# A change to a kernel

A Trainium2 kernel in Tile. Each change is traced through the code before it is run; then its result is given, and at the end why.

## The kernel

This version passes the check below.

~~~python
from contextlib import ExitStack
import concourse.bass as bass
import concourse.tile as tile
from concourse import mybir
from concourse.masks import make_identity, make_upper_triangular
from concourse._compat import with_exitstack
F32 = mybir.dt.float32
AF = mybir.ActivationFunctionType
ALU = mybir.AluOpType
AX = mybir.AxisListType
PSUM = bass.MemoryType.PSUM
P = 128
D = 512
KC = D // P
H = 16
DK = 64
DV = 128
M = 64
HG = 4
NG = H // HG
NQ = 4
FF = 2048
NFB = FF // P
NPB = NFB // 2
NSET = NFB // 4
HD = D // 2
TQ = 2 * P
EPS = 1e-5
CLAMP = 32.0
@with_exitstack
def gated_slot_attention_ffn_kernel(
    ctx: ExitStack,
    tc: tile.TileContext,
    x: bass.AP,
    wq: bass.AP,
    wk: bass.AP,
    wv: bass.AP,
    wg: bass.AP,
    ws: bass.AP,
    wo: bass.AP,
    gnw: bass.AP,
    w1: bass.AP,
    w2: bass.AP,
    w3: bass.AP,
    had: bass.AP,
    out: bass.AP,
):
    nc = tc.nc
    B, T, _ = x.shape
    NCB = T // P
    NCH = B * NCB
    of = out.rearrange("b t d -> (b t) d")
    NBLK = NCB // 4
    const = ctx.enter_context(tc.tile_pool(name="const", bufs=1))
    small = ctx.enter_context(tc.tile_pool(name="small", bufs=4))
    ident = const.tile([P, P], F32, name="ident")
    make_identity(nc, ident)
    causal = const.tile([P, P], F32, name="causal")
    make_upper_triangular(nc, causal, val=1.0, diag=True)
    mhalf = const.tile([P, 2 * NQ], F32, name="mhalf")
    nc.gpsimd.memset(mhalf, -0.5)
    gn = const.tile([P, 1], F32, name="gn")
    nc.sync.dma_start(out=gn, in_=gnw.rearrange("(p o) -> p o", o=1))
    causal4 = const.tile([P, NQ, P], F32, name="causal4")
    for i in range(NQ):
        nc.gpsimd.tensor_copy(causal4[:, i, :], causal)
    causal_b = causal4.rearrange("p (o q) t -> p o q t", o=1).to_broadcast([P, 2, NQ, P])
    def row_stats(src):
        st = small.tile([P, 6], F32, name="st")
        nc.vector.bn_stats(st, src)
        mv = small.tile([P, 2], F32, name="mv")
        nc.vector.bn_aggr(mv, st)
        rs = small.tile([P, 1], F32, name="lrs")
        nc.gpsimd.tensor_scalar(rs, mv[:, 1:2], 1.0, EPS, ALU.mult, ALU.add)
        nc.gpsimd.tensor_tensor(rs, rs, mhalf[:, 0:1], ALU.pow)
        return mv[:, 0:1], rs
    def normalize(t, stats):
        nc.vector.tensor_scalar(t, t, *stats, ALU.subtract, ALU.mult)
    LEFT = {1: 0, 2: 1, 3: 6, 4: 2, 5: 3, 6: 4, 7: 5}
    RIGHT = {1: 0, 2: 1, 3: 2, 4: 6, 5: 3, 6: 4, 7: 5}
    SUM = {1: "c1", 6: "c1", 7: "c1", 4: "c1", 5: "c2", 3: "c2", 2: "c3"}
    dram = ctx.enter_context(tc.tile_pool(name="dram", bufs=1, space=bass.MemoryType.DRAM))
    w2s = [dram.tile([P, 7, HD], F32, name=f"w2s{hb}") for hb in range(NPB)]
    w13s = [dram.tile([P, 7, 7, 2, P], F32, name=f"w13s{p}") for p in range(NSET)]
    fxd = [dram.tile([P, 7, 7, 2 * P], F32, name=f"fxd{j}") for j in range(NBLK)]
    yb = dram.tile([P, 7, 2, 2, 2 * P], F32, name="yb")
    yd = [dram.tile([P, D], F32, name=f"yd{n}") for n in range(NCH)]
    with ExitStack() as att:
        wp = att.enter_context(tc.tile_pool(name="wp", bufs=1))
        xp = att.enter_context(tc.tile_pool(name="xp", bufs=2))
        yp = att.enter_context(tc.tile_pool(name="yp", bufs=8))
        wpo = att.enter_context(tc.tile_pool(name="wpo", bufs=1))
        keep = att.enter_context(tc.tile_pool(name="keep", bufs=1))
        c2 = att.enter_context(tc.tile_pool(name="c2", bufs=2))
        c1 = att.enter_context(tc.tile_pool(name="c1", bufs=1))
        hp = att.enter_context(tc.tile_pool(name="hp", bufs=1))
        pps = att.enter_context(tc.tile_pool(name="pps", bufs=1, space=PSUM))
        pch = att.enter_context(tc.tile_pool(name="pch", bufs=1, space=PSUM))
        ps = [pps.tile([P, 2, 512], F32, name=f"ps{i}") for i in range(2)]
        def bank(at, width=P):
            return ps[at // 2][:, at % 2].rearrange("p (i t) -> p i t", t=width)
        def banks(at, width=P):
            return ps[at // 2].rearrange("p b (i t) -> p b i t", t=width)
        def flat(at):
            return ps[at // 2].rearrange("p b (i t) -> p (b i) t", t=P)
        hk = keep.tile([P, NQ, M], F32, name="hk")
        hv = keep.tile([P, NQ, DV], F32, name="hv")
        zc = keep.tile([1, NQ, P], F32, name="zc")
        xd = [dram.tile([P, 7, 2, P], F32, name=f"xd{n}") for n in range(NCB)]
        PAIRS = [(i, j, slice(j * DK, (j + 1) * DK)) for i in range(NQ) for j in range(2)]
        OPENS = (1, 2, 5)
        class Weights:
            def __init__(self, name, parts, raw=None, pool=wp):
                width = sum(p[1] for p in parts)
                self.t = pool.tile([P, 7, 2, width], F32, name=name)
                self.low = c1.tile([P, 2, width], F32, name="low", tag="low")
                self.raw = raw
                at = 0
                for src, n in parts:
                    for (i, j), dst in (
                        ((0, 0), self.t[:, 0]), ((0, 1), self.t[:, 1]), ((1, 1), self.t[:, 2]), ((1, 0), self.low),
                    ):
                        nc.sync.dma_start(
                            out=dst[:, :, at : at + n],
                            in_=src(j)[:, i * n : (i + 1) * n].rearrange("(c p) f -> p c f", p=P),
                        )
                    at += n
            def sums(self, k):
                t, low = self.t, self.low
                if k == 0:
                    if self.raw is not None:
                        self.raw(t[:, 0:3])
                        self.raw(low)
                    nc.vector.tensor_tensor(t[:, 3], low, t[:, 2], ALU.add)
                elif k == 1:
                    nc.vector.tensor_tensor(t[:, 5], t[:, 0], low, ALU.subtract)
                elif k == 2:
                    nc.vector.tensor_tensor(t[:, 4], t[:, 3], t[:, 0], ALU.subtract)
                else:
                    nc.vector.tensor_tensor(t[:, 6], t[:, 1], t[:, 4], ALU.subtract)
        def rows_of(src, g, width):
            return lambda j: src[j * HD : (j + 1) * HD, g * width : (g + 1) * width]
        def load_qks(g):
            return Weights("wqks", [(rows_of(a, g, HG * DK), P) for a in (wq, wk, ws)])
        def load_vg(g):
            return Weights("wvg", [(rows_of(a, g, HG * DV), HD) for a in (wv, wg)])
        def load_o(g):
            def scaled(a):
                nc.gpsimd.tensor_scalar(a, a, gn, 0.5, ALU.mult, ALU.mult)
            at = g * HG * DV
            return Weights("wo_", [(lambda j: wo[at + 2 * j * DV : at + (2 * j + 2) * DV, :], HD)], scaled, wpo)
        def right_factor(dst, tp):
            nc.scalar.copy(dst[:, 0:2].rearrange("p s c t -> p (s c) t"), tp[:, 0:4])
            nc.scalar.copy(dst[:, 2], tp[:, 6:8])
            b12 = tp[:, 4:6]
            nc.vector.tensor_tensor(dst[:, 3], b12, dst[:, 0], ALU.subtract)
            nc.vector.tensor_tensor(dst[:, 5], dst[:, 2], b12, ALU.subtract)
            nc.gpsimd.tensor_tensor(dst[:, 4], dst[:, 2], dst[:, 3], ALU.subtract)
            nc.gpsimd.tensor_tensor(dst[:, 6], dst[:, 1], dst[:, 4], ALU.subtract)
        class Unit:
            def __init__(self, width, multiply):
                self.multiply, self.kept = multiply, {}
                for c in ("c1", "c2", "c3"):
                    t = pch.tile([P, 512], F32, name=c, tag=c, bufs=2 if c == "c1" else 1)
                    setattr(self, c, t[:, 0:width])
            def sum(self, k):
                return getattr(self, SUM[k])
            def product(self, k):
                self.multiply(self.sum(k), k)
            def into(self, t, k):
                s = self.sum(k)
                if k in (1, 5, 6):
                    width = s.shape[1]
                    self.kept[k] = c1.tile([P, 512], F32, name=f"kept{k}")[:, 0:width]
                    nc.scalar.copy(self.kept[k], s)
                elif k == 4:
                    nc.scalar.copy(t[:, 2], s)
                else:
                    to, other = {2: (0, 1), 7: (3, 5), 3: (1, 6)}[k]
                    nc.vector.tensor_tensor(t[:, to], s, self.kept[other], ALU.add)
        class Step:
            def __init__(self, g, n):
                self.g, self.n, self.first, self.final = g, n, n == 0, n == NCB - 1
            def load_x(self):
                self.xb = xp.tile([P, 7, 2, P], F32, name="xb")
                if self.g:
                    nc.sync.dma_start(out=self.xb, in_=xd[self.n])
                    return
                self.xin = []
                for b in range(2):
                    t = yp.tile([P, D], F32, name="xin", tag="rows")
                    nc.sync.dma_start(out=t, in_=x[b, self.n * P : (self.n + 1) * P, :])
                    self.xin.append(t)
            def make_x(self):
                if self.g:
                    return
                tp = flat(0)
                for b in range(2):
                    for c in range(KC):
                        nc.tensor.transpose(tp[:, b * KC + c, :], self.xin[b][:, c * P : (c + 1) * P], ident)
                right_factor(self.xb, tp)
                nc.sync.dma_start(out=xd[self.n], in_=self.xb)
            def q(self, k):
                if k == 1:
                    self.t1 = c1.tile([P, NQ, 3 * P], F32, name="t1")
                    self.uq = Unit(3 * P, self.multiply_q)
                self.uq.product(k)
                self.uq.into(self.t1, k)
            def multiply_q(self, out, k):
                wt = w["qks"].t
                for c in range(2):
                    xk, wk_ = self.xb[:, RIGHT[k], c, :], wt[:, LEFT[k], c, :]
                    for i in range(3):
                        a, b = (wk_[:, i * P : (i + 1) * P], xk) if i < 2 else (xk, wk_[:, 2 * P :])
                        nc.tensor.matmul(
                            out[:, i * P : (i + 1) * P], lhsT=a, rhs=b,
                            start=(k in OPENS and c == 0 and i == 0), stop=(c == 1), skip_group_check=True,
                        )
            def exp_s(self):
                self.e = c2.tile([P, NQ, P], F32, name="e")
                if self.first:
                    self.e2 = self.e
                else:
                    self.e2 = c1.tile([P, NQ, P], F32, name="e2")
                nc.vector.tensor_scalar(self.e2, self.t1[:, :, 2 * P :], -CLAMP, CLAMP, ALU.max, ALU.min)
                nc.scalar.activation(self.e, self.e2, AF.Exp)
                if not self.first:
                    nc.scalar.activation(self.e2, self.e2, AF.Exp)
                    nc.gpsimd.tensor_tensor(self.e2[0:1], self.e2[0:1], zc, ALU.add)
            def v(self, k):
                if k == 1:
                    self.t2 = c2.tile([P, NQ, 512], F32, name="t2")
                    self.uv = Unit(512, self.multiply_v)
                self.uv.product(k)
                if k != 3:
                    self.uv.into(self.t2, k)
            def multiply_v(self, out, k):
                for c in range(2):
                    nc.tensor.matmul(
                        out, lhsT=self.xb[:, RIGHT[k], c, :], rhs=w["vg"].t[:, LEFT[k], c, :],
                        start=(k in OPENS and c == 0), stop=(c == 1), skip_group_check=True,
                    )
            def value(self, i, j):
                return self.t2[:, i, j * DV : (j + 1) * DV]
            def tanh(self):
                self.th = c1.tile([P, NQ, HD], F32, name="th", tag="big")
                nc.scalar.activation(self.th, self.t2[:, :, HD:], AF.Tanh, scale=0.5)
            def silu(self):
                gate = self.t2[:, :, HD:]
                nc.vector.scalar_tensor_tensor(gate, self.th, 1.0, gate, ALU.add, ALU.mult)
            def k_e_transposed(self):
                tp = flat(2)
                for i in range(NQ):
                    nc.tensor.transpose(tp[:, i, :], self.t1[:, i, P : 2 * P], ident)
                for i in range(NQ):
                    nc.tensor.transpose(tp[:, NQ + i, :], self.e[:, i, :], ident)
                self.ke = c1.tile([P, 2 * NQ, P], F32, name="ke")
                nc.scalar.copy(self.ke, tp)
            def running_sum(self):
                nc.tensor.matmul(bank(0), lhsT=causal, rhs=self.e2, start=True, stop=True)
                z = c1.tile([P, NQ, P], F32, name="z")
                nc.scalar.copy(z, bank(0))
                self.z = z
                if not self.final:
                    nc.sync.dma_start(out=zc, in_=z[P - 1 : P])
                self.iz = c1.tile([P, NQ, P], F32, name="iz")
                self.reciprocal(0)
            def reciprocal(self, half):
                h = slice(2 * half, 2 * half + 2)
                nc.vector.reciprocal(self.iz[:, h], self.z[:, h])
            def scores(self):
                aa, pn = banks(2), banks(0, M)
                q, k = self.t1[:, :, 0:P], self.t1[:, :, P : 2 * P]
                for i, j, h in PAIRS:
                    nc.tensor.matmul(aa[:, j, i], lhsT=k[h, i], rhs=q[h, i], start=True, stop=True)
                if not self.first:
                    for i, j, h in PAIRS:
                        nc.tensor.matmul(
                            pn[:, j, i], lhsT=q[h, i], rhs=hk[h, i, :],
                            start=(i == 0), stop=False, skip_group_check=True,
                        )
                self.a1 = c1.tile([P, 2, NQ, P], F32, name="a1", tag="a")
                nc.vector.tensor_tensor(self.a1, aa, causal_b, ALU.mult)
            def slots(self):
                pn = banks(0, M)
                for i, j, _ in PAIRS:
                    for th in (slice(0, DK), slice(DK, P)):
                        nc.tensor.matmul(
                            pn[th, j, i], lhsT=self.a1[:, j, i, th], rhs=self.e[:, i, j * M : (j + 1) * M],
                            start=self.first, stop=True, skip_group_check=True,
                        )
                if not self.final:
                    pk = bank(2, M)
                    for i, j, h in PAIRS:
                        nc.tensor.matmul(
                            pk[h, i], lhsT=self.ke[:, i, h], rhs=self.e[:, i, h], start=True, stop=True,
                        )
                    if self.first:
                        nc.scalar.copy(hk, pk[:, 0:NQ])
                    else:
                        nc.vector.tensor_tensor(hk, hk, pk[:, 0:NQ], ALU.add)
                self.r = r = c1.tile([P, NQ, 2 * M], F32, name="r")
                nc.vector.tensor_tensor(
                    r.rearrange("p q (j m) -> p j q m", j=2), pn[:, :, 0:NQ],
                    self.iz.rearrange("p q (j m) -> p j q m", j=2), ALU.mult,
                )
                self.r8 = r.rearrange("p q (j m) -> p (q j) m", j=2)
                mx = small.tile([P, 2 * NQ], F32, name="mx")
                nc.vector.tensor_reduce(mx, self.r8, AX.X, ALU.max)
                mxb = mx.rearrange("p (h o) -> p h o", o=1).to_broadcast([P, 2 * NQ, M])
                nc.vector.tensor_tensor(self.r8, self.r8, mxb, ALU.subtract)
                nc.scalar.activation(r, r, AF.Exp, scale=DK**-0.5)
            def softmax_sum(self):
                self.sm = small.tile([P, 2 * NQ], F32, name="sm")
                nc.vector.tensor_reduce(self.sm, self.r8, AX.X, ALU.add)
                nc.vector.reciprocal(self.sm, self.sm)
                nc.gpsimd.tensor_tensor(self.r, self.r, self.iz, ALU.mult)
            def softmax_end(self):
                smb = self.sm.rearrange("p (h o) -> p h o", o=1).to_broadcast([P, 2 * NQ, M])
                nc.vector.tensor_tensor(self.r8, self.r8, smb, ALU.mult)
            def r_transposed(self):
                for i in range(NQ):
                    nc.tensor.transpose(bank(0)[:, i, :], self.r[:, i, :], ident)
                self.rT = c1.tile([P, NQ, P], F32, name="rT")
                nc.scalar.copy(self.rT, bank(0))
            def scores2(self):
                aa, po = banks(2), banks(0)
                for i, j, h in PAIRS:
                    nc.tensor.matmul(
                        aa[:, j, i], lhsT=self.ke[h, NQ + i, :], rhs=self.rT[h, i, :], start=True, stop=True,
                    )
                if not self.first:
                    for i, j, h in PAIRS:
                        nc.tensor.matmul(
                            po[:, j, i], lhsT=self.rT[h, i, :], rhs=hv[h, i, :],
                            start=(i == 0), stop=False, skip_group_check=True,
                        )
                self.a2 = c1.tile([P, 2, NQ, P], F32, name="a2", tag="a")
                nc.vector.tensor_tensor(self.a2, aa, causal_b, ALU.mult)
            def values(self):
                po, pv = banks(0), bank(2)
                for i, j, _ in PAIRS:
                    for th in (slice(0, DK), slice(DK, P)):
                        nc.tensor.matmul(
                            po[th, j, i], lhsT=self.a2[:, j, i, th], rhs=self.value(i, j),
                            start=self.first, stop=True, skip_group_check=True,
                        )
                if not self.final:
                    for i, j, h in PAIRS:
                        nc.tensor.matmul(
                            pv[h, i], lhsT=self.e[:, i, h], rhs=self.value(i, j), start=True, stop=True,
                        )
                sq = c1.tile([P, 2, NQ, DV], F32, name="sq", tag="big")
                nc.scalar.activation(sq, po, AF.Square)
                self.gj = self.t2[:, :, HD:].rearrange("p q (j d) -> p j q d", d=DV)
                nc.vector.tensor_tensor(self.gj, po, self.gj, ALU.mult)
                if not self.final:
                    if self.first:
                        nc.scalar.copy(hv, pv)
                    else:
                        nc.vector.tensor_tensor(hv, hv, pv, ALU.add)
                ss = small.tile([P, 2 * NQ], F32, name="ss")
                nc.vector.tensor_reduce(ss, sq.rearrange("p j q d -> p (j q) d"), AX.X, ALU.add)
                nc.gpsimd.tensor_scalar(ss, ss, 1.0 / DV, EPS, ALU.mult, ALU.add)
                nc.gpsimd.tensor_tensor(ss, ss, mhalf, ALU.pow)
                ssb = ss.rearrange("p (j q o) -> p j q o", j=2, o=1).to_broadcast([P, 2, NQ, DV])
                nc.gpsimd.tensor_tensor(self.gj, self.gj, ssb, ALU.mult)
            def load_rows(self):
                self.rows = []
                for b in range(2):
                    t = yp.tile([P, D], F32, name="rows", tag="rows")
                    n = self.n
                    nc.sync.dma_start(out=t, in_=yd[b * NCB + n] if self.g else x[b, n * P : (n + 1) * P, :])
                    self.rows.append(t)
            def o_transposed(self):
                tp = flat(2)
                for b in range(2):
                    for i in range(2):
                        for j in range(2):
                            at = HD + j * DV
                            nc.tensor.transpose(
                                tp[:, b * 4 + i * 2 + j, :], self.t2[:, 2 * i + b, at : at + DV], ident
                            )
                self.ob = c1.tile([P, 7, 2, P], F32, name="ob")
                right_factor(self.ob, tp)
            def o(self, k):
                if k == 1:
                    self.uo = Unit(HD, self.multiply_o)
                self.uo.product(k)
                to = {1: (0, 0), 2: (0, 0), 5: (1, 1), 6: (0, 1), 3: (0, 1), 7: (1, 1), 4: (1, 0)}[k]
                y_ = self.rows[to[1]][:, to[0] * HD : (to[0] + 1) * HD]
                nc.vector.tensor_tensor(y_, self.uo.sum(k), y_, ALU.add)
            def multiply_o(self, out, k):
                for c in range(2):
                    nc.tensor.matmul(
                        out, lhsT=self.ob[:, RIGHT[k], c, :], rhs=w["o"].t[:, LEFT[k], c, :],
                        start=(k in OPENS and c == 0), stop=(c == 1), skip_group_check=True,
                    )
            def row_stats(self):
                if self.g == NG - 1:
                    self.stats = [row_stats(t) for t in self.rows]
            def store_rows(self):
                for b in range(2):
                    if self.g == NG - 1:
                        normalize(self.rows[b], self.stats[b])
                    nc.sync.dma_start(out=yd[b * NCB + self.n], in_=self.rows[b])
        hm = hp.tile([P, P], F32, name="hm")
        nc.sync.dma_start(out=hm, in_=had)
        def load_row(src, at):
            t = yp.tile([P, D], F32, name="raw", tag="rows")
            nc.sync.dma_start(out=t, in_=src[at * P : (at + 1) * P])
            return t
        def first_sums(eng, dst, a11, a12, a21, a22):
            eng.tensor_tensor(dst[:, 0], a21, a22, ALU.add)
            eng.tensor_tensor(dst[:, 2], a11, a21, ALU.subtract)
            eng.tensor_tensor(dst[:, 1], dst[:, 0], a11, ALU.subtract)
            eng.tensor_tensor(dst[:, 3], a12, dst[:, 1], ALU.subtract)
        def second_sums(eng, dst, b11, b12, b21, b22):
            eng.tensor_tensor(dst[0], b12, b11, ALU.subtract)
            eng.tensor_tensor(dst[2], b22, b12, ALU.subtract)
            eng.tensor_tensor(dst[1], b22, dst[0], ALU.subtract)
            eng.tensor_tensor(dst[3], b21, dst[1], ALU.subtract)
        def up_weights():
            todo = [(p, i, half) for p in range(NSET) for i in range(2) for half in range(2)]
            def load(p, i, half):
                return [load_row((w1, w3)[i], p + NSET * (2 * half + q)) for q in range(2)]
            def inner(d, src, at, n):
                t = hp.tile([P, 4, 2, P], F32, name="inner", tag="h3", bufs=4)[:, :, 0:n]
                first_sums(nc.vector, t, *(src(r, c) for r in range(2) for c in range(2)))
                o = d[:, at : at + n].rearrange("p m k t -> p k m t")
                for c in range(2):
                    nc.sync.dma_start(out=o[:, c], in_=src(0, c))
                nc.sync.dma_start(out=o[:, 2], in_=src(1, 1))
                for k in range(4):
                    nc.sync.dma_start(out=o[:, 3 + k], in_=t[:, k])
            def inners(d, wt, outer):
                inner(d, lambda r, c: wt[:, 0, r, :, c], 0, 2)
                yield
                inner(d, lambda r, c: wt[:, 1, r, 1:2, c], 2, 1)
                yield
                inner(d, lambda r, c: outer[:, 0:2, r, c], 3, 2)
                yield
                inner(d, lambda r, c: outer[:, 2:4, r, c], 5, 2)
            raws, rest = load(*todo[0]), iter(())
            both = hp.tile([P, 2, 2, 2, 2, 2, P], F32, name="both", tag="h1")
            for n, (p, i, half) in enumerate(todo):
                next(rest, None)
                yield
                wt = both[:, n // 2 % 2]
                tp = ps[1].rearrange("p q (c t) -> p q c t", t=P)
                for q in range(2):
                    for c in range(KC):
                        nc.tensor.transpose(tp[:, q, c], raws[q][:, c * P : (c + 1) * P], ident)
                nc.scalar.copy(wt[:, half].rearrange("p i a b t -> p i (a b) t"), tp)
                next(rest, None)
                yield
                next(rest, None)
                if half:
                    outer = hp.tile([P, 4, 2, 2, P], F32, name="outer", tag="h2")
                    first_sums(nc.vector, outer, *(wt[:, r, :, c] for r in range(2) for c in range(2)))
                    rest = inners(w13s[p][:, :, :, i], wt, outer)
                yield
                if n + 1 < len(todo):
                    raws = load(*todo[n + 1])
                yield
            for _ in rest:
                yield
        def down_weights():
            for pair in ((0, 2), (1, 3)):
                wh = hp.tile([P, 2, NFB, P], F32, name="wh", tag="h1")
                t0 = None
                def product(n):
                    nc.tensor.matmul(bank(0), lhsT=hm, rhs=t0, start=True, stop=True)
                    nc.scalar.copy(wh[:, n // 4, n % 4 * 4 : n % 4 * 4 + 4], bank(0))
                def load(n):
                    t = yp.tile([P, D], F32, name="raw", tag="rows")
                    at = n % 4 * D
                    nc.sync.dma_start(out=t, in_=w2[pair[n // 4] * P : (pair[n // 4] + 1) * P, at : at + D])
                    return t
                raw = load(0)
                for n in range(8):
                    if n:
                        product(n - 1)
                    yield
                    for c in range(4):
                        nc.tensor.transpose(bank(2)[:, c, :], raw[:, c * P : (c + 1) * P], ident)
                    t0 = hp.tile([P, 4, P], F32, name="t0", tag="h3", bufs=4)
                    nc.scalar.copy(t0, bank(2))
                    yield
                    yield
                    if n < 7:
                        raw = load(n + 1)
                    yield
                product(7)
                for i in range(2):
                    ping = hp.tile([P, NFB, P], F32, name="ping", tag="h2")
                    for s in range(4):
                        src, dst = (wh[:, i], ping) if s % 2 == 0 else (ping, wh[:, i])
                        a = src.rearrange("p (a two s) d -> p a two s d", two=2, s=1 << s)
                        o = dst.rearrange("p (a two s) d -> p a two s d", two=2, s=1 << s)
                        nc.vector.tensor_tensor(o[:, :, 0], a[:, :, 0], a[:, :, 1], ALU.add)
                        nc.vector.tensor_tensor(o[:, :, 1], a[:, :, 0], a[:, :, 1], ALU.subtract)
                        yield
                j = pair[0] * P
                for hb in range(NPB):
                    b11, b21, b12, b22 = (wh[:, i, hb + h * NPB] for i in range(2) for h in range(2))
                    t = hp.tile([P, 4, P], F32, name="t", tag="h3", bufs=4)
                    nc.vector.tensor_tensor(t[:, 0], b12, b11, ALU.subtract)
                    nc.gpsimd.tensor_tensor(t[:, 2], b22, b12, ALU.subtract)
                    nc.vector.tensor_tensor(t[:, 1], b22, t[:, 0], ALU.subtract)
                    nc.gpsimd.tensor_tensor(t[:, 3], b21, t[:, 1], ALU.subtract)
                    o = w2s[hb][:, :, j : j + P]
                    for at, b in enumerate((b11, b21, b22)):
                        nc.sync.dma_start(out=o[:, at], in_=b)
                    nc.sync.dma_start(out=o[:, 3:7], in_=t)
                    if hb % 2:
                        yield
        def rows_transposed(step):
            n = step.n
            if n % 4 == 0:
                y["T"] = hp.tile([P, KC, 2, 2, TQ], F32, name="yT", tag="h1")
            tp = flat(0)
            for b in range(2):
                for c in range(KC):
                    nc.tensor.transpose(tp[:, b * KC + c, :], step.rows[b][:, c * P : (c + 1) * P], ident)
            at = n % 2 * P
            for b in range(2):
                nc.scalar.copy(y["T"][:, :, b, n % 4 // 2, at : at + P], tp[:, b * KC : (b + 1) * KC])
        def block(j):
            b11, b12, b21, b22 = (y["T"][:, 2 * r : 2 * r + 2, c] for r in range(2) for c in range(2))
            def tile_(name):
                return hp.tile([P, 2, 2, TQ], F32, name=name, tag="h3", bufs=4)
            halves = hp.tile([P, 2, 4, TQ], F32, name="halves", tag="h2")
            made = []
            def inner(m, src):
                t = halves[:, len(made) % 2]
                made.append(m)
                second_sums(nc.vector, [t[:, k] for k in range(4)], *(src[:, r, c] for r in range(2) for c in range(2)))
                o = fxd[j][:, m]
                nc.sync.dma_start(out=o[:, 0:2], in_=src[:, :, 0])
                nc.sync.dma_start(out=o[:, 2], in_=src[:, 1, 1])
                nc.sync.dma_start(out=o[:, 3:7], in_=t)
            t1, t2, t3, t4 = (tile_(f"y{k}") for k in (1, 2, 3, 4))
            second_sums(nc.gpsimd, (t1, t2, t3, t4), b11, b12, b21, b22)
            for m, src in enumerate((b11, b21, b22, t1, t2, t3, t4)):
                if m == 3:
                    yield
                inner(m, src)
                yield
        def work():
            for _ in range(4):
                yield
            yield from up_weights()
            while not y["second"]:
                yield
            yield from down_weights()
        y = {"second": False}
        pieces = [work()]
        steps = [Step(g, n) for g in range(NG) for n in range(NCB)]
        w, nw = {}, {}
        def run(new, now, before, old):
            def do(step, name, *args):
                if step is not None:
                    getattr(step, name)(*args)
            g = now.g if now is not None else NG
            last = now is not None and now.final and g + 1 < NG
            o_last = old is not None and old.final and old.g + 1 < NG
            opens = now is not None and now.first
            o_opens = o_last or now is steps[0]
            if opens:
                w["qks"] = nw.pop("qks")
            do(now, "q", 1)
            do(old, "o", 3)
            if new is not steps[1]:
                do(new, "load_x")
            do(old, "o", 6)
            do(now, "q", 5)
            do(old, "o", 7)
            do(new, "make_x")
            y["second"] = new is not None and new.g > 0
            next(pieces[0], None)
            if opens:
                nw["vg"].sums(0)
            do(now, "q", 2)
            do(old, "o", 4)
            if o_last:
                nw["o"] = load_o(old.g + 1)
            do(old, "row_stats")
            next(pieces[0], None)
            if opens:
                nw["vg"].sums(1)
            do(now, "q", 6)
            if opens:
                nw["vg"].sums(2)
            do(now, "q", 3)
            next(pieces[0], None)
            do(old, "store_rows")
            do(before, "r_transposed")
            do(now, "q", 7)
            do(before, "scores2")
            if opens:
                nw["vg"].sums(3)
            do(now, "q", 4)
            if last:
                nw["qks"] = load_qks(g + 1)
            do(now, "exp_s")
            if opens:
                w["vg"] = nw.pop("vg")
            do(now, "v", 1)
            do(before, "load_rows")
            do(before, "values")
            do(now, "v", 5)
            if o_opens:
                nw["o"].sums(0)
            do(now, "running_sum")
            do(now, "v", 2)
            if o_opens:
                nw["o"].sums(1)
            do(now, "k_e_transposed")
            do(now, "v", 6)
            if last:
                nw["qks"].sums(0)
            do(now, "scores")
            do(now, "reciprocal", 1)
            do(now, "v", 7)
            if o_opens:
                nw["o"].sums(2)
            do(now, "slots")
            do(now, "v", 3)
            if now is not None:
                now.uv.into(now.t2, 3)
            do(now, "softmax_sum")
            do(before, "o_transposed")
            do(now, "softmax_end")
            do(now, "v", 4)
            if last:
                nw["vg"] = load_vg(g + 1)
                nw["qks"].sums(1)
            do(now, "tanh")
            if o_opens:
                nw["o"].sums(3)
            if before is not None and before.first:
                w["o"] = nw.pop("o")
            do(before, "o", 1)
            if last:
                nw["qks"].sums(2)
            do(before, "o", 5)
            do(now, "silu")
            do(before, "o", 2)
            if last:
                nw["qks"].sums(3)
            next(pieces[0], None)
            if old is not None and old.g == NG - 1 and old.n < NCB - 4:
                rows_transposed(old)
                if old.n % 4 == 3:
                    pieces[0] = block(old.n // 4)
        with tc.manual_schedule(
            engines={mybir.EngineType.PE, mybir.EngineType.DVE, mybir.EngineType.Activation, mybir.EngineType.Pool}
        ):
            steps[0].load_x()
            nw["qks"] = load_qks(0)
            steps[1].load_x()
            nw["vg"] = load_vg(0)
            nw["o"] = load_o(0)
            steps[0].make_x()
            for k in range(4):
                nw["qks"].sums(k)
            N = len(steps)
            for i in range(N + 2):
                run(*(steps[j] if 0 <= j < N else None for j in (i + 1, i, i - 1, i - 2)))
            for _ in pieces[0]:
                pass
    xp = ctx.enter_context(tc.tile_pool(name="fxb", bufs=1, reuse_waits="tile"))
    wp = ctx.enter_context(tc.tile_pool(name="fw13", bufs=2, reuse_waits="tile"))
    ap_ = ctx.enter_context(tc.tile_pool(name="facc", bufs=4, reuse_waits="tile"))
    hp = ctx.enter_context(tc.tile_pool(name="fhid", bufs=2, reuse_waits="tile"))
    w2p = ctx.enter_context(tc.tile_pool(name="fw2", bufs=2, reuse_waits="tile"))
    rp = ctx.enter_context(tc.tile_pool(name="fres", bufs=1, reuse_waits="tile"))
    pdn = ctx.enter_context(tc.tile_pool(name="pdn", bufs=1, reuse_waits="tile", space=PSUM))
    pup = ctx.enter_context(tc.tile_pool(name="pup", bufs=1, reuse_waits="tile", space=PSUM))
    NU = NBLK * NSET
    OUTER = (1, 2, 5, 3, 6, 7, 4)
    DELAY = 9
    INNER = (1, 5, 6, 2, 7, 3, 4)
    BLOCK = {1: 0, 2: 0, 5: 3, 7: 3, 6: 1, 3: 1, 4: 2}
    ENDS = (2, 7, 3, 4)
    def sums(pool, width, name):
        return {c: pool.tile([P, width], F32, name=name + c, tag=c, bufs=2 if c == "c1" else 1) for c in ("c1", "c2", "c3")}
    xb = {}
    def load_x(blk, at):
        xb[at] = xp.tile([P, 7, TQ], F32, name=f"xb{at}")
        nc.sync.dma_start(out=xb[at], in_=fxd[blk][:, at])
    def load_w(u, i):
        t = wp.tile([P, 7, 2, P], F32, name="w13")
        nc.sync.dma_start(out=t, in_=w13s[u % NSET][:, LEFT[OUTER[i]]])
        return t
    later = []
    def after(slots, f):
        later.append([slots, f])
    def slot():
        for e in later:
            e[0] -= 1
        for e in [e for e in later if e[0] <= 0]:
            later.remove(e)
            e[1]()
    def silu(h, at, src):
        a21 = h["a21"]
        hid = h["hid"]
        place = {11: hid[:, :, 0], 21: hid[:, :, 1], 22: hid[:, :, 2], 12: a21}[at]
        o = place.rearrange("p i (j t) -> p i j t", j=2)
        v = src.rearrange("p (i j) t -> p i j t", j=2)
        gate, lin = v[:, :, :, 0:TQ], v[:, :, :, TQ:]
        nc.scalar.activation(o, gate, AF.Silu)
        def piece(i):
            nc.gpsimd.tensor_tensor(o[:, i], o[:, i], lin[:, i], ALU.mult)
            if at == 12:
                nc.gpsimd.tensor_tensor(hid[:, i, 5], hid[:, i, 0], a21[:, i], ALU.subtract)
            elif at == 22:
                nc.gpsimd.tensor_tensor(hid[:, i, 3], a21[:, i], hid[:, i, 2], ALU.add)
                nc.gpsimd.tensor_tensor(hid[:, i, 4], hid[:, i, 3], hid[:, i, 0], ALU.subtract)
            elif at == 21:
                nc.gpsimd.tensor_tensor(hid[:, i, 6], hid[:, i, 1], hid[:, i, 4], ALU.subtract)
        for i in range(2):
            after(2 + i, lambda i=i: piece(i))
    def up(u, h):
        blk, p = divmod(u, NSET)
        h["hid"] = hp.tile([P, 2, 7, 2 * TQ], F32, name="hid")
        h["a21"] = hp.tile([P, 2, 2 * TQ], F32, name="a21", bufs=1)
        t = {}
        def add(into, s, b, first=None):
            nc.vector.tensor_tensor(into[:, b], s, (into if first is None else first)[:, b], ALU.add)
        for i, m in enumerate(OUTER):
            w, left, right = ws.pop(0), LEFT, xb[RIGHT[m]]
            if i < 6 or u + 1 < NU:
                ws.append(load_w(u + (i + 1) // 7, (i + 1) % 7))
            to, first = {5: ("v", None), 3: ("w", "v"), 1: ("u", None), 2: ("x", "u")}.get(m, ("u", "u"))
            if to not in t:
                t[to] = ap_.tile([P, 4, 2 * TQ], F32, name="acc_" + to, tag="acc")
            if i == 3:
                h["w2"] = w2p.tile([P, 2, 7, HD], F32, name="w2t")
                for j in range(2):
                    nc.sync.dma_start(out=h["w2"][:, j], in_=w2s[p + j * NSET])
            c = sums(pup, 2 * TQ, "u")
            for k in INNER:
                s = c[SUM[k]]
                for j in range(2):
                    nc.tensor.matmul(
                        s[:, j * TQ : (j + 1) * TQ], lhsT=w[:, LEFT[k], j, :], rhs=right[:, RIGHT[k], :],
                        start=(k in (1, 2, 5) and j == 0), stop=True, skip_group_check=True,
                    )
                b = BLOCK[k]
                if k in (1, 5, 6, 4):
                    if first is None:
                        nc.scalar.copy(t[to][:, b], s)
                    else:
                        add(t[to], s, b, t[first])
                else:
                    add(t[to], s, b)
                if m in (6, 7) and k in ENDS:
                    o = t["w" if m == 6 else "v"][:, b]
                    nc.gpsimd.tensor_tensor(o, o, t["u"][:, b], ALU.add)
                if k == 4:
                    if p == NSET - 1 and blk + 1 < NBLK:
                        load_x(blk + 1, RIGHT[m])
                    if m in (2, 6, 7, 4):
                        at, src = {2: (11, "x"), 6: (12, "w"), 7: (22, "v"), 4: (21, "u")}[m]
                        silu(h, at, t[src])
                yield
    def down(u, h):
        blk, p = divmod(u, NSET)
        for k in range(4):
            if p == 0:
                for i in range(2):
                    r = rp.tile([P, D], F32, name="res", tag=f"res{i}{k}")
                    nc.sync.dma_start(out=r, in_=yd[i * NCB + blk * 4 + k])
                    res[i, k] = r
            c = sums(pdn, HD, "d")
            for m in INNER:
                s = c[SUM[m]]
                for i in range(2):
                    nc.tensor.matmul(
                        s, lhsT=h["hid"][:, i, LEFT[m], k * P : (k + 1) * P], rhs=h["w2"][:, i, RIGHT[m], :],
                        start=(m in (1, 2, 5) and i == 0), stop=(i == 1), skip_group_check=True,
                    )
                i, j = divmod(BLOCK[m], 2)
                r = res[i, k][:, j * HD : (j + 1) * HD]
                nc.vector.tensor_tensor(r, s, r, ALU.add)
                yield
            if p == NSET - 1:
                rows = [(res[i, k], i * NCB + blk * 4 + k) for i in range(2)]
                stats = [row_stats(t) for t, _ in rows]
                def finish(rows=rows, stats=stats):
                    for (t, n), st in zip(rows, stats):
                        normalize(t, st)
                        nc.sync.dma_start(out=of[n * P : (n + 1) * P, :], in_=t)
                after(2, finish)
    def last_block():
        j = NBLK - 1
        n = KC * 4 * TQ
        room = hp.tile([P, 2, 7, 2 * TQ], F32, name="room", tag="hid").rearrange("p a b c -> p (a b c)")
        yT = room[:, 0:n].rearrange("p (c b j t) -> p c b j t", c=KC, b=2, j=2)
        t1, t2, t4 = (
            room[:, n + i * 4 * TQ : n + (i + 1) * 4 * TQ].rearrange("p (r c t) -> p r c t", r=2, c=2) for i in range(3)
        )
        rows = w2p.tile([P, 2, 7, HD], F32, name="rows", tag="w2t").rearrange("p a b c -> p (a b c)")
        rows = [rows[:, i * D : (i + 1) * D] for i in range(6)]
        todo = [(b, k) for k in range(4) for b in range(2)]
        def load(i):
            b, k = todo[i]
            nc.sync.dma_start(out=rows[i % 6], in_=yd[b * NCB + 4 * j + k])
        for i in range(6):
            load(i)
        yield
        for i, (b, k) in enumerate(todo):
            tp = pdn.tile([P, KC, P], F32, name="tpy", tag=("c2", "c3")[i % 2])
            for c in range(KC):
                nc.tensor.transpose(tp[:, c, :], rows[i % 6][:, c * P : (c + 1) * P], ident)
            nc.scalar.copy(yT[:, :, b, k // 2, k % 2 * P : k % 2 * P + P], tp)
            if i + 6 < len(todo):
                load(i + 6)
            yield
        b11, b12, b21, b22 = (yT[:, 2 * r : 2 * r + 2, c] for r in range(2) for c in range(2))
        def store(m, src):
            nc.sync.dma_start(out=yb[:, m], in_=src)
        store(0, b11)
        store(1, b21)
        store(2, b22)
        for m, dst, a, b in ((3, t1, b12, b11), (4, t2, b22, t1), (6, t4, b21, t2), (5, t1, b22, b12)):
            nc.gpsimd.tensor_tensor(dst, a, b, ALU.subtract)
            store(m, dst)
            yield
        for m in range(7):
            t = rp.tile([P, 2, 2, TQ], F32, name="inner")
            nc.sync.dma_start(out=t, in_=yb[:, m])
            o = fxd[j][:, m]
            nc.sync.dma_start(out=o[:, 0:2], in_=yb[:, m, :, 0])
            nc.sync.dma_start(out=o[:, 2], in_=yb[:, m, 1, 1])
            c11, c12, c21, c22 = (t[:, r, c] for r in range(2) for c in range(2))
            yield
            yield
            for k, dst, a, b in ((3, c11, c12, c11), (5, c12, c22, c12), (4, c22, c22, c11), (6, c21, c21, c22)):
                nc.vector.tensor_tensor(dst, a, b, ALU.subtract)
                nc.sync.dma_start(out=o[:, k], in_=dst)
                yield
    res = {}
    with tc.manual_schedule(
        engines={mybir.EngineType.PE, mybir.EngineType.DVE, mybir.EngineType.Activation, mybir.EngineType.Pool}
    ):
        for at in (RIGHT[m] for m in OUTER):
            load_x(0, at)
        ws = [load_w(0, 0)]
        last, queue, done = last_block(), [], 0
        next(last)
        def next_down():
            while queue:
                if next(queue[0], 0) is None:
                    return
                queue.pop(0)
        for u in range(NU):
            h = {}
            ups = up(u, h)
            for n in range(49):
                next(ups)
                slot()
                if n % (6 if u else 2) == 1 and n < (49 if u else 26):
                    next(last, None)
                while done < ((u - 1) * 49 + n + 1 - DELAY) * 4 // 7:
                    next_down()
                    done += 1
                    slot()
            for _ in ups:
                pass
            queue.append(down(u, h))
        while done < NU * 28:
            if done == (NU - 1) * 28:
                while later:
                    slot()
            next_down()
            done += 1
            slot()
        next_down()
        while later:
            slot()
_INS = [
    "L0_attn_hidden_states", "L0_attn_Wq", "L0_attn_Wk", "L0_attn_Wv", "L0_attn_Wg",
    "L0_attn_Ws", "L0_attn_Wo", "L0_attn_g_norm_weight", "L0_ffn_W1", "L0_ffn_W2", "L0_ffn_W3",
]
def _hadamard(np):
    i = np.arange(P)
    ones = np.zeros((P, P), np.int64)
    for k in range(7):
        ones += ((i[:, None] >> k) & 1) & ((i[None, :] >> k) & 1)
    scale = np.float32(1 / np.sqrt(FF))
    return np.where(ones % 2 == 0, scale, -scale).astype(np.float32)
def kernel(**inputs):
    import numpy as np
    import concourse.bacc as bacc
    from concourse.bass_utils import run_bass_kernel_spmd
    nc = bacc.Bacc("TRN2", target_bir_lowering=False, num_devices=1)
    arrays, args = {}, []
    def given(name, a):
        a = np.ascontiguousarray(a)
        arrays[name] = a
        args.append(nc.dram_tensor(name, a.shape, mybir.dt.from_np(a.dtype), kind="ExternalInput").ap())
    for name in _INS:
        given(f"in_{name}", inputs[name])
    given("hadamard", _hadamard(np))
    shape = np.shape(inputs["L0_attn_hidden_states"])
    args.append(nc.dram_tensor("out_0", shape, F32, kind="ExternalOutput").ap())
    with tile.TileContext(nc) as tc:
        gated_slot_attention_ffn_kernel(tc, *args)
    r = run_bass_kernel_spmd(nc, [arrays], core_ids=[0])
    return r.results[0]["out_0"]
~~~

## The check

Each version is built for the chip and then run in the instruction-level simulator with its race detector on. The run must end, and the outputs must be finite and agree with the reference within bounds. A version can fail by a data race, a semaphore race, a deadlock, NaN or inf, wrong values, a read of memory that it has not written, or a refusal by the build. The simulator fills memory that was never written with NaN and refuses most reads of bytes that still belong to an earlier tile. Tile gives a tile its slot at its first write; tiles of one tag take their slots in the order in which the code first writes them, while other ready work may be reordered; a deadlock over slots is found when the kernel is built. The race detector takes semaphore waits and drains, with what follows from them, as order. Queue order serves between TensorE's matmuls and transposes, except in the row-tile case below; on another engine it does not order a compute instruction's write after an earlier compute instruction's read, whatever the distance. It also counts as data races, when nothing orders them, two engines on one PSUM bank and 32-partition quadrant, reads included; two matmuls from different row tiles of one tiling mode into one bank and quadrant; and two Pool instructions in which different Q7 cores both read or both write the same 16 partitions, the cores being counted from each operand's start partition. A wait on an engine's compute instruction covers its earlier compute instructions. Most reads of SBUF or PSUM bytes last written under another tensor's name are refused, padding included.

## Change 1, to the kernel above

~~~diff
--- before.py
+++ after.py
@@ -541,10 +541,11 @@
                 nc.sync.dma_start(out=o[:, 2], in_=src[:, 1, 1])
                 nc.sync.dma_start(out=o[:, 3:7], in_=t)
             t1, t2, t3, t4 = (tile_(f"y{k}") for k in (1, 2, 3, 4))
-            second_sums(nc.gpsimd, (t1, t2, t3, t4), b11, b12, b21, b22)
+            for o, a, b in ((t1, b12, b11), (t3, b22, b12), (t2, b22, t1), (t4, b21, t2)):
+                for c in range(2):
+                    nc.vector.tensor_tensor(o[:, c], a[:, c], b[:, c], ALU.subtract)
+                    yield
             for m, src in enumerate((b11, b21, b22, t1, t2, t3, t4)):
-                if m == 3:
-                    yield
                 inner(m, src)
                 yield
         def work():
@@ -610,12 +611,8 @@
             do(before, "load_rows")
             do(before, "values")
             do(now, "v", 5)
-            if o_opens:
-                nw["o"].sums(0)
             do(now, "running_sum")
             do(now, "v", 2)
-            if o_opens:
-                nw["o"].sums(1)
             do(now, "k_e_transposed")
             do(now, "v", 6)
             if last:
@@ -623,13 +620,14 @@
             do(now, "scores")
             do(now, "reciprocal", 1)
             do(now, "v", 7)
-            if o_opens:
-                nw["o"].sums(2)
             do(now, "slots")
             do(now, "v", 3)
             if now is not None:
                 now.uv.into(now.t2, 3)
             do(now, "softmax_sum")
+            if o_opens:
+                nw["o"].sums(0)
+                nw["o"].sums(1)
             do(before, "o_transposed")
             do(now, "softmax_end")
             do(now, "v", 4)
@@ -638,6 +636,7 @@
                 nw["qks"].sums(1)
             do(now, "tanh")
             if o_opens:
+                nw["o"].sums(2)
                 nw["o"].sums(3)
             if before is not None and before.first:
                 w["o"] = nw.pop("o")
~~~

### Trace

1. The diff, hunk by hunk.
 - `block(j)`: one `second_sums(nc.gpsimd, ...)` becomes eight Vector half-subtractions with a `yield` after each. The `m == 3` yield goes. Touched: yT (tag h1), t1..t4 (tag h3, bufs=4), `halves` (tag h2).
 - `nw["o"].sums(0)` and `sums(1)` move to after `softmax_sum`. Touched: `wo_`, `low`.
 - `sums(2)` moves to after `tanh`, just before `sums(3)`.

2. Arithmetic of the block sums. The order t1=b12-b11, t3=b22-b12, t2=b22-t1, t4=b21-t2 is that of `second_sums`: dst[0], dst[2], dst[1], dst[3]. Each `o[:, c]` is [P, 2→index, TQ], and b11 is `y["T"][:, 2r:2r+2, c]`, shape [P,2,2,TQ], so `[:, c]` gives matching [P,2,TQ] shapes. All operands are SBUF F32 starting at partition 0, legal on Vector. Values close.

3. Moved o sums. `sums(0)` scales t[:,0:3] and low on Pool, then writes t[:,3]; 1 writes 5, 2 writes 4 from 3, 3 writes 6 from 4. That order is kept. The consumer is `do(before, "o", 1)`, after `w["o"] = nw.pop("o")`, which still follows `sums(3)`.

4. Is the single `low` slot reused too early? `load_o` is issued in the run where old is final. Inside `run`, `load_qks` and `load_vg` are issued only when `now.final`, a different run, since old and now are two steps apart and NCB exceeds 2. In run 0, vg's low is last read by `sums(1)`, before o's sums. Closed.

5. Pacing of the block generator. `run` calls `next(pieces[0])` four times: after `make_x`, after `row_stats`, after q 3, and at the end. Then comes `rows_transposed(old)`, and `pieces[0] = block(...)` at n % 4 == 3.
 Before: call 1 does all sums plus inner(b11), call 2 inner(b21), call 3 inner(b22), call 4 only the m == 3 yield. So every yT read was issued within four calls.
 After: calls 1-4 issue t1 c0, t1 c1, t3 c0, t3 c1. Calls 5-8 issue t2 (b22) and t4 (b21). Calls 9-11 issue inner(b11), inner(b21), inner(b22), whose subtractions and DMAs read yT. Calls 12-15 handle t1..t4.
 Fifteen yields fit the sixteen calls before replacement, so no piece is dropped.

6. Does anything claim yT's slot inside those sixteen calls? After call 4, old.n = 4 and `if n % 4 == 0: y["T"] = hp.tile(..., tag="h1")` runs. Pool `hp` has bufs=1 and h1 gives no override: one slot. The same `rows_transposed` writes the new yT by `nc.scalar.copy(y["T"]...)`, issued before calls 5-11. The block holds views of the old tile, so its reads stay on the old tile.

7. Does old.n = 4 ever get there? The guard is `old.n < NCB - 4`, and T is not printed, so NCB has to be bounded by the passing code.
 `work()` yields 4 + 16·4 + 3 = 71 times through `up_weights`, then 2·(32 + 8 + 4) = 88 in `down_weights`: 159.
 NCB=4: N=16, runs 0..17, 72 calls; call 72 tests `y["second"]` in run 17, where new is None, so False, and the final drain `for _ in pieces[0]` would never end.
 NCB=8: the piece is replaced after run 24+3+2 = 29, or 120 calls, under 159, leaving w2s unfinished although `up` loads it for `down`.
 NCB=12: replaced after run 41, 168 calls, enough.
 `NBLK = NCB // 4` and the block loads need a multiple of four. The passing kernel therefore has NCB ≥ 12, and n = 4 is below NCB − 4 = 8. The guard lets it through.

8. Following the wait. The Activation copy into the new yT needs the old yT released, which needs the Vector subtractions of calls 5-11 and inner's DMAs. `tc.manual_schedule` names PE, DVE, Activation and Pool, so the copy stays ahead of the next run's Activation work. That work includes `nc.scalar.copy(self.kept[k], s)` for q 1. Call 5 precedes q 2 on Vector, but call 6 follows q 2, whose `nc.vector.tensor_tensor(t[:, to], s, self.kept[other], ALU.add)` waits on that Activation copy. Activation waits for Vector reads that sit behind an instruction waiting for Activation: a cycle.

9. Could h3 or h2 fail sooner? h3 has four slots for t1..t4, whose earlier users have ended, and `halves` is one tile per block. Neither closes a cycle before the yT one.

10. Weighing. The weight-sum moves hold, as does the arithmetic. The first fault is the single h1 slot: the second yT is first written while seven later pieces still have to read the first. It is certain on every schedule, and a slot cycle is found when the kernel is built. Forecast: deadlock.

Verdict before the run: it deadlocks (chance of passing: 4 in 100).

### Result

The version deadlocked.

~~~text
DeadlockException: Deadlock detected!
Tile xb_16572 (needed by I-16573, InstDMACopy from kernel.py::187) is waiting for a slot of tag 'xb' (without tag= or offset=, a tile's tag is its name) of pool 'xp' (bufs=2); all of that tag's slots are held by xb_15970, xb_16274.
Tile yT_16248 (needed by I-16257, InstTensorCopy from kernel.py::528) is waiting for a slot of tag 'h1' of pool 'hp' (bufs=1); all of that tag's slots are held by yT_15062.
Tile rows_17328 (needed by I-17329, InstDMACopy from kernel.py::373) is waiting for a slot of tag 'rows' (without tag= or offset=, a tile's tag is its name) of pool 'yp' (bufs=8); all of that tag's slots are held by rows_16089, rows_16091, rows_16388, rows_16390, rows_16704, rows_16706, rows_17026, rows_17028.
If the tiles on a line above must be live at the same time, raise bufs= for their tag or give some of them another tag.
  line 909, in kernel: with tile.TileContext(nc) as tc:
~~~

## Trying a fix

Steps 6 and 8 found it: `yT_16248`, first written by the copy at line 528, waits on the sole `h1` slot, held by `yT_15062`. Step 5 gives the bound a repair must restore: every read of the old `yT` issued within four `next(pieces[0], None)` calls.

~~~diff
--- before.py
+++ after.py
@@ -542,10 +542,12 @@
                 nc.sync.dma_start(out=o[:, 3:7], in_=t)
             t1, t2, t3, t4 = (tile_(f"y{k}") for k in (1, 2, 3, 4))
-            for o, a, b in ((t1, b12, b11), (t3, b22, b12), (t2, b22, t1), (t4, b21, t2)):
+            for m, (o, a, b) in enumerate(((t1, b12, b11), (t3, b22, b12), (t2, b22, t1), (t4, b21, t2))):
                 for c in range(2):
                     nc.vector.tensor_tensor(o[:, c], a[:, c], b[:, c], ALU.subtract)
-                    yield
-            for m, src in enumerate((b11, b21, b22, t1, t2, t3, t4)):
-                inner(m, src)
+                if m < 3:
+                    inner(m, (b11, b21, b22)[m])
+                yield
+            for m, src in enumerate((t1, t2, t3, t4)):
+                inner(m + 3, src)
                 yield
         def work():
~~~

Calls 1 to 4 now issue all eight Vector halves and the three `inner` pieces that read `yT`, before `rows_transposed` claims `h1` again. Four more calls finish `t1` to `t4`, within the sixteen available. No tile grows, and `h3` still serves four tiles. The remaining risk is a fault in the moved `nw["o"]` sums that the deadlock hid; their order against `low` and the pop of `w["o"]` looks sound. Chance of passing: 90 in 100.

The patched version passed the check.

The pass confirms that restoring the bound removes the deadlock. The bound of four calls is enough rather than necessary: by step 8, a Vector read issued in call 5 still comes ahead of `q` 2, the Vector work that waits for the held Activation copy. The pass also shows that the moved `nw["o"]` sums, kept in this run, hid no second fault for the check; the patched version was not run on a chip. The patch cures the fault. The sums stay on Vector, but the `yield` between the two halves of each is given up. A second `h1` slot is another place to mend, if 16 KiB per partition is free.

## Why change 1 failed

The rule comes from the code and the message: a slot must be free before its next tile's first write, and `manual_schedule` fixes the order on each named engine. A release that depends on work queued behind that write's own dependents can never come.

Before the change, the block issued its whole yT work in its first three calls, and the fourth call only yielded. The next tile's first write therefore came after every read of the old one.

On a chip. The build stops while the instructions are being ordered, so no program exists and nothing reaches a chip.

The trace in hindsight. The forecast was right, by the right cause. Steps 5 to 8 decided it, and steps 5, 6 and 8 hold as written.

Step 7 is wrong to call NCB = 12 enough. There the first yT is written after run 38, or 156 calls, while calls 157-159 of `down_weights` still read `wh` in the same single `h1` slot, so the printed kernel would meet the same kind of cycle. The passing kernel therefore has NCB of at least 16, and the conclusion that n = 4 is reached stands.

T is not printed. Step 7 inferred its bound from the passing code, and the message confirms that a second yT was requested while the first was held.

To carry over. When a generator's work is split into more yields, count the calls made before the next tile of a single-slot tag is first written, and check that no read of the old tile is queued behind that write on its own engine, or behind work on another engine that waits, directly or through others, for that write's engine to get past it. Issuing every read of the old tile before that write is the simple way to be sure.
